# A change to a kernel

A Trainium2 kernel in raw Bass. Each change is traced through the code before it is run; then its result is given, and at the end why.

## The inputs

The reference program's inputs, by name, type and shape:

~~~text
L0_attn_x: float32 [8, 256, 256]
L0_attn_Wq: float32 [256, 2048]
L0_attn_bq: float32 [2048]
L0_attn_Wk: float32 [256, 512]
L0_attn_bk: float32 [512]
L0_attn_Wv: float32 [256, 512]
L0_attn_bv: float32 [512]
L0_attn_Wo: float32 [2048, 256]
L0_attn_bo: float32 [256]
L0_ffn_router_w: float32 [64, 256]
L0_ffn_w1: float32 [64, 96, 256]
L0_ffn_v1: float32 [64, 96, 256]
L0_ffn_w2: float32 [64, 96, 256]
~~~

## The kernel

This version passes the check below. Parts that the changes do not touch are left out, as marked.

~~~python
import concourse.bass as bass
from concourse import mybir
from contextlib import ExitStack, contextmanager
import numpy as np
B, S, D = 8, 256, 256
P = 128
T = B * S
TILES = T // P
KD = D // P
H, DH, KV = 16, 128, 4
G = H // KV
E, F, C = 64, 96, 32
EG = 4
GROUPS = E // EG
ROW = D + E
# ... lines 16 to 18 left out
SCALE = 1.0 / float(np.sqrt(DH))
# ... lines 20 to 22 left out
WORK_PER_BLOCK = KV * (G + 1) + KD + STEPS + 4 + 2
# ... lines 24 to 32 stand in the diff
    def add(self, n=1):
        self.fixed += n
        return self.now()
    def now(self, back=0):
        value = self.fixed - back
        return value if self.turn is None else self.turn + value
# ... lines 39 to 41 left out
        before = [t.fixed for t, _ in rates]
# ... lines 43 to 50 left out
def macaron_kernel(nc, x_in, wq_in, bq_in, wk_in, bk_in, wv_in, bv_in, wo_in, bo_in, router_in, up_in, down_in, out):
    f32, f32r, i32, u32 = mybir.dt.float32, mybir.dt.float32r, mybir.dt.int32, mybir.dt.uint32
    ALU, ACT, AX = mybir.AluOpType, mybir.ActivationFunctionType, mybir.AxisListType
    ds = bass.ds
    table = nc.dram_tensor("token_table", (T + 1, ROW), f32).ap()
    ctx = ExitStack()
    with ctx:
        def sem(name):
            return ctx.enter_context(nc.semaphore(name))
        def sb(stack, name, shape, dt=f32):
# ... lines 61 to 67 stand in the diff
        bk = sb(ctx, "bk", [P, KV])
        bv = sb(ctx, "bv", [P, KV])
# ... lines 70 to 74 left out
        slot_token = sb(ctx, "slot_token", [P, GROUPS])
        slot_index = sb(ctx, "slot_index", [P, GROUPS], u32)
        slot_weight = sb(ctx, "slot_weight", [P, GROUPS])
        held_token = sb(ctx, "held_token", [P, GROUPS])
        last_token = sb(ctx, "last_token", [P, 2])
        limit = sb(ctx, "limit", [1, 1], i32)
        zero_row = sb(ctx, "zero_row", [1, ROW])
        negmax, rowsum, rowinv = (sb(ctx, name, [P, 2, 4]) for name in ("negmax", "rowsum", "rowinv"))
        UP, DOWN = EG * KD * 2 * F, EG * D
        def homes(stack, name, count):
            ups, downs = sb(stack, f"up_{name}", [P, count, UP]), sb(stack, f"down_{name}", [P, count, DOWN])
            return [(ups[:, n, :].rearrange("p (j k f) -> p j k f", j=EG, k=KD), downs[:, n, :].rearrange("p (j d) -> p j d", j=EG),
# ... lines 87 to 138 stand in the diff
            q = [sb(attention, f"q_{n}", [P, 2, G, BT], f32r) for n in ("hi", "lo")]
            k = [sb(attention, f"k_{n}", [P, 2, BT], f32r) for n in ("hi", "lo")]
            v = [sb(attention, f"v_{n}", [P, 4, KV * DH], f32r) for n in ("hi", "lo")]
            probs = sb(attention, "probs", [P, 2, 4, S])
            probsT = [sb(attention, f"probsT_{n}", [P, 2, 2, S], f32r) for n in ("hi", "lo")]
            o = [sb(attention, f"o_{n}", [P, 2, 2, S], f32r) for n in ("hi", "lo")]
            yT = sb(attention, "yT", [P, KD, BT])
        bank = [ctx.enter_context(nc.psum_tensor(f"bank{n}", [P, 512], f32)) for n in range(8)]
        sums_ps = [[bank[4], bank[6], bank[7], bank[3]], [bank[0], bank[1], bank[2], bank[5]]]
# ... lines 148 to 154 stand in the diff
        constants = sem("constants")
        key_raw = sem("key_raw")
        key_ready = sem("key_ready")
        setup_link = sem("setup_link")
        link = sem("dve_link")
        zero_stored = sem("zero_stored")
        xn_ready = sem("xn_ready")
# ... lines 162 to 178 left out
        slot_ready = sem("slot_ready")
        table_written = sem("table_written")
        gathered = [sem(f"gathered{n}") for n in range(RING)]
        slotsT_raw = sem("slotsT_raw")
        slotsT_ready = sem("slotsT_ready")
        up_done = sem("up_done")
        gate_ready = sem("gate_ready")
        hidden_ready = sem("hidden_ready")
        hiddenT_raw = sem("hiddenT_raw")
        hiddenT_ready = sem("hiddenT_ready")
# ... lines 189 to 194 stand in the diff
        sum_free = [sem(f"sum_free{n}") for n in range(2)]
        sum_link = [sem(f"sum_link{n}") for n in range(2)]
        sumT_zeroed = sem("sumT_zeroed")
        sumT_ready = sem("sumT_ready")
        last_token_ready = sem("last_token_ready")
        last_token_raw = sem("last_token_raw")
# ... lines 201 to 217 left out
        y_raw = sem("y_raw")
# ... lines 219 to 242 stand in the diff
                       ("v", 1, 0), ("q", 2, 0), ("q", 3, 0)]
        SCORES_AT = 6
        def fills(n, last):
            if last and n >= 12:
                return []
            kv = (n // 4 + 1) % KV
# ... lines 249 to 252 left out
            tile = {14: 0, 15: 1, 0: 2, 16: 2, 1: 3}.get(n)
# ... lines 254 to 269 stand in the diff
            for n in range(4):
                sp.dma_start(x[:, 4 * n:4 * n + 4, :],
# ... lines 272 to 281 stand in the diff
                sp.dma_start(up_home, up_in[g * P:g * P + P, :].rearrange("p (j k f) -> p j k f", j=EG, k=KD)).then_inc(loaded, 16)
                rows = min(P, GROUPS * F - g * F)
                sp.dma_start(down_home[0:rows], down_in[g * F:g * F + rows, :].rearrange("f (j d) -> f j d", j=EG)).then_inc(loaded, 16)
            def expert_layer(layer):
                rows = table[0:T, :].rearrange("(h p b) e -> h p b e", h=2, p=P)
                for n in range(4):
                    sp.wait_ge(xn_ready, xn_seen.add(4))
                    for half in range(2):
                        sp.dma_start(rows[half, :, 2 * n:2 * n + 2, 0:D],
                                     xn[:, 4 * n + half:4 * n + half + 3:2, :]).then_inc(table_written, 16)
                sp.wait_ge(weights_ready, weights_seen.add())
# ... lines 293 to 325 stand in the diff
            most = nc.sync.value_load(limit[0:1, 0:1], min_val=0, max_val=T)
            with nc.sync.If(most >= T // 2):
                sp.wait_ge(late_final[1], B // 2)
            result = out.rearrange("(b h p) d -> h p b d", h=2, p=P)
            sp.dma_start(result[1], x[:, 1:TILES:2, :]).then_inc(out_stored, 16)
            for m in range(B // 2):
                sp.wait_ge(x_final, B // 2 + m + 1)
                sp.dma_start(result[0, :, 2 * m:2 * m + 2, :], x[:, 4 * m:4 * m + 3:2, :]).then_inc(out_stored, 16)
            sp.wait_ge(out_stored, 16 * (1 + B // 2))
# ... lines 335 to 346 stand in the diff
            scales = Tally(scaled_ready)
            masks, inv, slot_seen = Tally(chosen_ready), Tally(winv_ready), Tally(slot_ready)
            written = Tally(table_written)
            moved, weighed = Tally(slotsT_raw), Tally(weight_ready)
            def expert_layer(layer):
# ... lines 352 to 371 left out
                for g in range(GROUPS):
                    if g >= RING:
                        pool.wait_ge(slotsT_raw, moved.add())
                        pool.wait_ge(weight_ready, weighed.add())
                    nc.gpsimd.indirect_dma_start(
                        out=slots[:, g % RING, :], out_offset=None, in_=table[:, :],
                        in_offset=bass.IndirectOffsetOnAxis(ap=slot_index[:, g:g + 1], axis=0),
# ... lines 379 to 393 stand in the diff
        def _(act):
            xnT_seen, logits_seen, shift_seen = Tally(xnT_raw), Tally(logits_raw), Tally(shifted)
# ... lines 396 to 417 stand in the diff
                if layer == 0:
                    warm(ACT.Exp)
                def copies(i, parity, before=True):
# ... lines 421 to 426 left out
                    nc.scalar.copy(logitsT[:], bank[3 + parity][0:E, :]).then_inc(logitsT_ready, 1)
                def copy_logits(i):
                    act.wait_ge(logits_raw, logits_seen.add())
                    nc.scalar.copy(logits[:, 4 * i:4 * i + 4, :].rearrange("p t e -> p (t e)"),
                                   bank[2][:, 0:4 * E]).then_inc(logits_ready, 1)
# ... lines 432 to 439 stand in the diff
                nc.scalar.activation(expw[:], expw[:], ACT.Exp).then_inc(exps, 1)
# ... lines 441 to 469 stand in the diff
            def take_high(dst, bias=None):
                act.wait_ge(work_ready, work_seen.add())
                src = work_ps[uses[0] % 2]
                uses[0] += 1
                src = src[:] if dst.ndim == 2 else src[:].rearrange("p (h s) -> p h s", h=2)
# ... lines 475 to 497 left out
            def step(n, last=False):
# ... lines 499 to 512 left out
                    output()
# ... lines 514 to 521 stand in the diff
                take_fill(*job)
# ... lines 523 to 533 left out
        def _(dve):
            linked = Tally(link)
# ... lines 536 to 542 stand in the diff
            tie(last)
            logits_seen, key_seen, pairs_seen = Tally(logits_ready), Tally(key_ready), Tally(chosenT_raw)
# ... lines 545 to 553 stand in the diff
                    last = nc.vector.bn_stats(stats[:, a, :], x[:, a, :])
# ... lines 555 to 575 left out
            def moments(a, b):
                for step in moment_steps(a, b):
                    step()
                dve.wait_ge(link, linked.now())
            def normalise(a, b):
# ... lines 581 to 602 stand in the diff
                    for a in range(4 * n, 4 * n + 4):
                        last = nc.vector.max(top8[:, a, :], logits[:, a, :])
# ... lines 605 to 638 left out
                for dst in (slot_token, slot_index):
                    nc.vector.tensor_scalar(dst[:], bank[4][:, 0:GROUPS], -1.0, float(T), ALU.mult, ALU.add).then_inc(slot_ready, 1)
# ... lines 641 to 668 stand in the diff
# ... lines 669 to 674 left out
            def add_early(m):
# ... lines 676 to 685 stand in the diff
# ... lines 686 to 688 left out
# ... lines 689 to 706 stand in the diff
# ... lines 707 to 762 left out
            def step(n, i=None, last=False):
# ... lines 764 to 784 left out
# ... lines 785 to 792 stand in the diff
# ... lines 793 to 816 left out
        def _(pe):
            mm = nc.tensor.matmul
            xn_seen, xnT_seen, logits_taken = Tally(xn_ready), Tally(xnT_ready), Tally(logits_ready)
            chosen_seen, keys_seen = Tally(chosen_ready), Tally(first_ready)
# ... lines 821 to 853 stand in the diff
                def logits_of(n):
                    pe.wait_ge(logitsT_ready, logitsT_seen.add())
                    if logits_taken.now() > 0:
                        pe.wait_ge(logits_ready, logits_taken.now())
# ... lines 858 to 890 left out
                for j in range(EG):
# ... lines 892 to 920 stand in the diff
# ... lines 921 to 935 left out
            def work(*needed):
                back = min([1] + [uses[0] - last_use[what] for what in needed])
                if issued.turn is not None or issued.fixed > back:
                    pe.wait_ge(work_taken, issued.now(back=back))
# ... lines 940 to 942 left out
            def three(dst, w, m, start, stop, shared=False):
# ... lines 944 to 953 stand in the diff
                elif what == "v":
# ... lines 955 to 983 left out
# ... lines 984 to 989 stand in the diff
# ... lines 990 to 1002 left out
            def step(n, last=False):
# ... lines 1004 to 1023 left out
                product.then_inc(work_ready, 1)
# ... lines 1025 to 1038 stand in the diff
                    step(n)
# ... lines 1040 to 1068 left out
~~~

## The check

Each version is built for the chip and then run in the instruction-level simulator with its race detector on. The run must end, and the outputs must be finite and agree with the reference within bounds. A version can fail by a data race, a semaphore race, a deadlock, NaN or inf, wrong values, a read of memory that it has not written, or a refusal by the build. The simulator fills memory that was never written with NaN and refuses most reads of bytes that still belong to an earlier tile.

## Change 1, to the kernel above

~~~diff
--- before.py
+++ after.py
@@ -24,9 +24,10 @@
 CHUNK = 256
 RING = 8
 CHUNKS = T // CHUNK
-PARTS = 4
-PG = GROUPS // PARTS
-SPLITS = KD + 2 + 2
+FIRST = 2 * CHUNK
+MARKS = 4
+PG = FIRST // CHUNK
+PARTS = GROUPS // PG
 class Tally:
     def __init__(self, sem):
         self.sem, self.fixed, self.turn = sem, 0, None
@@ -61,7 +62,7 @@
             return stack.enter_context(nc.sbuf_tensor(name, shape, dt))
         x = sb(ctx, "x", [P, TILES, D])
         ident = sb(ctx, "ident", [P, P])
-        token_of_column = sb(ctx, "token_of_column", [P, CHUNK])
+        token_of_column = sb(ctx, "token_of_column", [P, FIRST])
         quadrant = sb(ctx, "quadrant", [P, EG])
         router_w = sb(ctx, "router_w", [P, KD, E])
         bq = sb(ctx, "bq", [P, H])
@@ -87,52 +88,59 @@
                      sem(f"loaded_{name}{n}")) for n in range(count)]
         with ExitStack() as lent:
             homes_q = homes(lent, "q", 4)
+        with ExitStack() as lent:
+            sb(lent, "place_of_wq_hi", [P, KD, H * DH])
+            wq_raw = sb(lent, "wq_raw", [P, KD, H * DH])
+            sb(lent, "place_of_wk_hi", [P, KD, KV * DH])
+            wk_raw = sb(lent, "wk_raw", [P, KD, KV * DH])
+            sb(lent, "place_of_wv_hi", [P, KD, KV * DH])
+            wv_raw = sb(lent, "wv_raw", [P, KD, KV * DH])
         wq = [sb(ctx, f"wq_{n}", [P, KD, H * DH], f32r) for n in ("hi", "lo")]
         wk = [sb(ctx, f"wk_{n}", [P, KD, KV * DH], f32r) for n in ("hi", "lo")]
         wv = [sb(ctx, f"wv_{n}", [P, KD, KV * DH], f32r) for n in ("hi", "lo")]
         with ExitStack() as lent:
             homes_o = homes(lent, "o", 3)
+        with ExitStack() as lent:
+            sb(lent, "place_of_wo_hi", [P, H, D])
+            wo_raw = sb(lent, "wo_raw", [P, H, D])
         wo = [sb(ctx, f"wo_{n}", [P, H, D], f32r) for n in ("hi", "lo")]
         moe = ExitStack()
         with moe:
-            with ExitStack() as ring:
-                homes_r = homes(ring, "r", 3)
-            with ExitStack() as ring:
-                onehot = sb(ring, "onehot", [P, PARTS, PG, CHUNK], f32r)
-                sb(ring, "rest_of_homes", [P, 3 * (UP + DOWN) - GROUPS * CHUNK])
-                router = ExitStack()
-                with router:
-                    xn = sb(router, "xn", [P, TILES, D])
-                    xnT = sb(router, "xnT", [P, 2, 2, KD, P])
-                    logitsT = sb(router, "logitsT", [E, 4 * P])
-                    logits = sb(router, "logits", [P, TILES, E])
-                    top8 = sb(router, "top8", [P, TILES, 8])
-                    struck = sb(router, "struck", [P, TILES, E])
-                    chosen = sb(router, "chosen", [P, TILES // 2, 2, E])
-                    expw = sb(router, "expw", [P, TILES, E])
-                    wsum = sb(router, "wsum", [P, 2, TILES])
-                    exp8 = sb(router, "exp8", [P, TILES, 8])
-                    key_i32 = sb(router, "key_i32", [P, T // 2], i32)
-                    key_of_column = sb(router, "key_of_column", [P, T // 2])
-                    keys = sb(router, "keys", [P, T // 2])
-                    best = sb(router, "best", [P, C])
-                    merged = sb(router, "merged", [E, 2 * C])
-                    slot_keys = sb(router, "slot_keys", [E, C])
-                    pieces = [sb(router, f"piece{n}", [P, 2048]) for n in range(3)]
-                experts = ExitStack()
-                with experts:
-                    slots = sb(experts, "slots", [P, RING, ROW])
-                    slotsT = sb(experts, "slotsT", [P, 2, KD, P])
-                    gate = sb(experts, "gate", [P, 2, F])
-                    hidden = sb(experts, "hidden", [P, 2, F])
-                    hiddenT = sb(experts, "hiddenT", [F, 2, P])
-                    weight4 = sb(experts, "weight4", [P, 2, EG])
-                    y_parts = sb(experts, "y_parts", [P, GROUPS, 2, D], f32r)
-                    with ExitStack() as ring:
-                        homes_e = homes(ring, "e", 3)
-                    sumT = sb(experts, "sumT", [P, KD, T])
-                    wo_piece = sb(experts, "wo_piece", [P, 2048])
-                    sb(experts, "rest_of_homes_e", [P, 3 * (UP + DOWN) - KD * T - 2048])
+            homes_r = homes(moe, "r", 4)
+            with ExitStack() as lent:
+                homes_s = homes(lent, "s", 1)
+                slots = sb(lent, "slots", [P, RING, ROW])
+            with ExitStack() as lent:
+                sumT = sb(lent, "sumT", [P, KD, T])
+            router = ExitStack()
+            with router:
+                sb(router, "place_of_home_s_", [P, UP + DOWN])
+                xn = sb(router, "xn", [P, TILES, D])
+                xnT = sb(router, "xnT", [P, 2, 2, KD, P])
+                logitsT = sb(router, "logitsT", [E, 4 * P])
+                logits = sb(router, "logits", [P, TILES, E])
+                top8 = sb(router, "top8", [P, TILES, 8])
+                struck = sb(router, "struck", [P, TILES, E])
+                chosen = sb(router, "chosen", [P, TILES // 2, 2, E])
+                expw = sb(router, "expw", [P, TILES, E])
+                wsum = sb(router, "wsum", [P, 2, TILES])
+                exp8 = sb(router, "exp8", [P, TILES, 8])
+                key_i32 = sb(router, "key_i32", [P, T // 2], i32)
+                key_of_column = sb(router, "key_of_column", [P, T // 2])
+                keys = sb(router, "keys", [P, T // 2])
+                best = sb(router, "best", [P, C])
+                merged = sb(router, "merged", [E, 2 * C])
+                slot_keys = sb(router, "slot_keys", [E, C])
+            experts = ExitStack()
+            with experts:
+                sb(experts, "place_of_home_s_and_slots", [P, UP + DOWN + RING * ROW])
+                onehot = sb(experts, "onehot", [P, MARKS, FIRST], f32r)
+                slotsT = sb(experts, "slotsT", [P, 2, KD, P])
+                gate = sb(experts, "gate", [P, 2, F])
+                hidden = sb(experts, "hidden", [P, 2, F])
+                hiddenT = sb(experts, "hiddenT", [F, 2, P])
+                weight4 = sb(experts, "weight4", [P, 2, EG])
+                y_parts = sb(experts, "y_parts", [P, GROUPS, 2, D], f32r)
         with ExitStack() as attention:
             xn4 = sb(attention, "xn4", [P, 4, D])
             xT = [sb(attention, f"xT_{n}", [P, KD, BT], f32r) for n in ("hi", "lo")]
@@ -148,7 +156,7 @@
         scores_ps, probsT_ps, work_ps, out_ps = bank[0:2], bank[2:4], bank[4:6], bank[6:8]
         x_loaded = [sem(f"x_loaded{n}") for n in range(4)]
         small_loaded = sem("small_loaded")
-        piece_loaded = [sem(f"piece_loaded{n}") for n in range(5)]
+        wk_loaded, wq_loaded, wv_loaded, wo_loaded = (sem(f"{name}_loaded") for name in ("wk", "wq", "wv", "wo"))
         weights_high = sem("weights_high")
         weights_split = sem("weights_split")
         bq_scaled = sem("bq_scaled")
@@ -189,6 +197,8 @@
         down_done = sem("down_done")
         weight_ready = sem("weight_ready")
         y_high = sem("y_high")
+        marked = sem("marked")
+        summed = sem("summed")
         down_free = sem("down_free")
         onehot_free = [sem(f"onehot_free{n}") for n in range(2)]
         onehot_ready = [sem(f"onehot_ready{n}") for n in range(2)]
@@ -219,24 +229,27 @@
         yT_ready = sem("yT_ready")
         y_ready = sem("y_ready")
         attention_done = sem("attention_done")
-        layer_homes = [homes_r + homes_o + homes_e + homes_r + homes_o[:1] + homes_r,
-                       homes_q + homes_r + homes_o + homes_e + homes_q[:3]]
-        AHEAD = [len(homes_r + homes_o), len(homes_q + homes_r + homes_o)]
-        last_of_e = [max(g for g in range(GROUPS) if layer_homes[layer][g] in homes_e) for layer in range(2)]
+        layer_homes = [homes_r + homes_q + homes_o + homes_s + homes_r,
+                       homes_q + homes_r + homes_s + homes_o + homes_q]
+        AHEAD = GROUPS - 4
+        done_with_s = [homes_[:AHEAD].index(homes_s[0]) + 1 for homes_ in layer_homes]
+        done_with_q = layer_homes[0].index(homes_q[-1]) + 1
+        done_with_o = layer_homes[0].index(homes_o[-1]) + 1
         def home(layer, g):
             return layer_homes[layer][g]
         def loads_before(layer, g):
             place = home(layer, g)[2]
             return sum(home(l, n)[2] is place for l in range(2) for n in range(GROUPS) if (l, n) <= (layer, g))
-        def halves(t, n):
-            return [w[:, n * H // 2:(n + 1) * H // 2, :] for w in t]
-        splits = [(pieces[kd][:], wq_in[kd * P:kd * P + P, :], [(pieces[kd][:], *[w[:, kd, :] for w in wq])], SCALE) for kd in range(KD)]
-        both = pieces[2][:].rearrange("p (w k n) -> p w k n", w=2, k=KD)
-        splits.append((None, None, [(both[:, n], *[w[:] for w in t]) for n, t in enumerate((wk, wv))], 1.0))
-        wide = wo_piece[:].rearrange("p (h d) -> p h d", d=D)
-        for n in range(2):
-            splits.append((wide, wo_in[n * T // 2:(n + 1) * T // 2, :].rearrange("(h p) d -> p h d", p=P),
-                           [(wide, *halves(wo, n))], 1.0))
+        def heads_of(t, kv):
+            return t[:, :, G * kv * DH:G * (kv + 1) * DH]
+        def rows_of(t, kv):
+            return t[:, G * kv:G * (kv + 1), :]
+        splits = [(wk_loaded, wk_raw[:], [w[:] for w in wk], 1.0),
+                  (wq_loaded, heads_of(wq_raw, 0), [heads_of(w, 0) for w in wq], SCALE),
+                  (wv_loaded, wv_raw[:], [w[:] for w in wv], 1.0)]
+        splits += [(wq_loaded, heads_of(wq_raw, kv), [heads_of(w, kv) for w in wq], SCALE) for kv in range(1, KV)]
+        splits += [(wo_loaded, rows_of(wo_raw, kv), [rows_of(w, kv) for w in wo], 1.0) for kv in range(KV)]
+        Q_SPLIT, O_SPLIT = [2, 4, 5, 6], [7, 8, 9, 10]
         def place(n):
             return n // 4 % KV, n % 4 // 2, n % 2
         first_fills = [("xT", 0, 0), ("xT", 1, 0), ("k", 0, 0), ("q", 0, 0), ("q", 1, 0), ("v", 0, 0),
@@ -254,16 +267,15 @@
             if tile is not None:
                 more.append(("v", tile, 0))
             return more
-        def each_chunk(engine, most, run):
-            def two(pair):
-                for n in range(2):
-                    c = pair * 2 + n
-                    with engine.If(most >= c * CHUNK):
-                        run(c, bank[n])
-            two(0)
-            with engine.If(most >= 2 * CHUNK):
+        def each_chunk(engine, most, run, before=None):
+            with engine.If(most >= FIRST):
+                if before:
+                    before()
                 with engine.Fori(1, CHUNKS // 2) as pair:
-                    two(pair)
+                    for n in range(2):
+                        c = pair * 2 + n
+                        with engine.If(most >= c * CHUNK):
+                            run(c, bank[6 + n])
         block = ctx.enter_context(nc.Block())
         @block.sync
         def _(sp):
@@ -272,10 +284,6 @@
                              x_in[512 * n:512 * n + 512, :].rearrange("(a p) d -> p a d", p=P)).then_inc(x_loaded[n], 16)
             for dst, src in ((router_w, router_in), (bq, bq_in), (bk, bk_in), (bv, bv_in), (bo, bo_in)):
                 sp.dma_start(dst[:], src).then_inc(small_loaded, 16)
-            for n in range(KD):
-                sp.dma_start(splits[n][0], splits[n][1]).then_inc(piece_loaded[n], 16)
-            for n, src in enumerate((wk_in, wv_in)):
-                sp.dma_start(both[:, n], src.rearrange("(k p) n -> p k n", p=P)).then_inc(piece_loaded[2], 16)
             xn_seen, weights_seen, downs_seen = Tally(xn_ready), Tally(weights_ready), Tally(down_done)
             def load(layer, g):
                 up_home, down_home, loaded = home(layer, g)
@@ -293,33 +301,29 @@
                 for half in range(2):
                     sp.dma_start(rows[half, :, :, D:ROW],
                                  expw[:, half:TILES:2, :]).then_inc(table_written, 16)
-                sp.wait_ge(slot_ready, 2 * layer + 2)
-                if layer == 0:
-                    sp.wait_ge(weights_split, 4)
                 sp.wait_ge(gathered[3], 16 * (GROUPS // RING * layer + 1))
-                groups, loads = ((5, 4), (2, 1))[layer]
                 before = downs_seen.now()
-                for g in range(AHEAD[layer], GROUPS):
+                for g in range(AHEAD, GROUPS):
                     earlier = [n for n in range(g) if home(layer, n) is home(layer, g)]
-                    after = max([(g - AHEAD[layer]) * groups // loads] + [n + 1 for n in earlier])
-                    if after:
-                        sp.wait_ge(down_done, before + after)
-                    if layer == 0 and g == GROUPS - 3:
-                        assert earlier[-1] >= last_of_e[0]
-                        sp.dma_start(splits[3][0], splits[3][1]).then_inc(piece_loaded[3], 16)
+                    sp.wait_ge(down_done, before + earlier[-1] + 1)
                     load(layer, g)
                 downs_seen.add(GROUPS)
-            for g in range(AHEAD[0]):
+            for g in range(AHEAD):
                 load(0, g)
             expert_layer(0)
-            sp.wait_ge(weights_split, 5)
-            sp.dma_start(splits[4][0], splits[4][1]).then_inc(piece_loaded[4], 16)
+            sp.wait_ge(down_done, done_with_q)
+            sp.dma_start(wk_raw[:], wk_in.rearrange("(k p) n -> p k n", p=P)).then_inc(wk_loaded, 16)
+            for n in range(KD):
+                sp.dma_start(wq_raw[:, n, :], wq_in[n * P:n * P + P, :]).then_inc(wq_loaded, 16)
+            sp.dma_start(wv_raw[:], wv_in.rearrange("(k p) n -> p k n", p=P)).then_inc(wv_loaded, 16)
+            sp.wait_ge(down_done, done_with_o)
+            sp.dma_start(wo_raw[:], wo_in.rearrange("(h p) d -> p h d", p=P)).then_inc(wo_loaded, 16)
             sp.wait_ge(work_ready, len(first_fills) + len(fills(0, False)) + 1 + (BLOCKS - 1) * (WORK_PER_BLOCK - 2)
                        + sum(len(fills(n, True)) + 1 for n in range(1, 11)) + len(fills(11, True)))
             for g in range(len(homes_q)):
                 load(1, g)
             sp.wait_ge(attention_done, 1)
-            for g in range(len(homes_q), AHEAD[1]):
+            for g in range(len(homes_q), AHEAD):
                 load(1, g)
             expert_layer(1)
             sp.wait_ge(limit_ready, 2)
@@ -335,12 +339,12 @@
         @block.gpsimd
         def _(pool):
             nc.gpsimd.memset(ident[:], 0.0).then_inc(setup_link, 1)
-            nc.gpsimd.iota(key_i32[:, 0:CHUNK], pattern=[[1, CHUNK]], base=0, channel_multiplier=0).then_inc(setup_link, 1)
+            nc.gpsimd.iota(key_i32[:, 0:FIRST], pattern=[[1, FIRST]], base=0, channel_multiplier=0).then_inc(setup_link, 1)
             nc.gpsimd.memset(zero_row[:], 0.0).then_inc(setup_link, 1)
             pool.wait_ge(setup_link, 3)
             nc.gpsimd.affine_select(out=ident[:], in_=ident[:], compare_op=ALU.not_equal, fill=1.0, base=0,
                                     pattern=[[-1, P]], channel_multiplier=1).then_inc(constants, 1)
-            nc.gpsimd.tensor_copy(token_of_column[:], key_i32[:, 0:CHUNK]).then_inc(constants, 1)
+            nc.gpsimd.tensor_copy(token_of_column[:], key_i32[:, 0:FIRST]).then_inc(constants, 1)
             pool.wait_ge(constants, 2)
             pool.dma_start(table[T:T + 1, :], zero_row[0:1, :]).then_inc(zero_stored, 16)
             raw, tops, exp_seen = Tally(key_raw), Tally(top8_ready), Tally(exps)
@@ -379,15 +383,11 @@
                     ).then_inc(gathered[g % RING], 16)
                 moved.add(RING)
                 weighed.add(RING)
-                pool.wait_ge(down_done, GROUPS * layer + last_of_e[layer] + 1)
-                nc.gpsimd.memset(sumT[:], 0.0).then_inc(sumT_zeroed, 1)
-            def split_low(n):
-                for m, (whole, hi, lo) in enumerate(splits[n][2]):
-                    pool.wait_ge(weights_high, sum(len(p[2]) for p in splits[:n]) + m + 1)
-                    nc.gpsimd.tensor_tensor(lo, whole, hi.bitcast(f32), ALU.subtract).then_inc(weights_split, 1)
+                pool.wait_ge(slotsT_raw, GROUPS * (layer + 1))
+                pool.wait_ge(weight_ready, GROUPS * (layer + 1))
+                pool.wait_ge(down_done, GROUPS * layer + done_with_s[layer])
+                nc.gpsimd.memset(sumT[:, :, FIRST:T], 0.0).then_inc(sumT_zeroed, 1)
             expert_layer(0)
-            for n in range(3, 5):
-                split_low(n)
             pool.wait_ge(attention_done, 1)
             expert_layer(1)
         @block.scalar
@@ -396,22 +396,23 @@
             logitsT_seen = Tally(logitsT_raw)
             sT_seen, up_seen, hT_seen, down_seen = Tally(slotsT_raw), Tally(up_done), Tally(hiddenT_raw), Tally(down_done)
             weight_seen = Tally(weight_ready)
-            def slot_step(s, parity, nxt, cur, prev):
-                if prev:
-                    act.wait_ge(hiddenT_raw, hT_seen.add())
-                    nc.scalar.copy(hiddenT[:, 1 - parity, :], bank[5 - parity][0:F, 0:P]).then_inc(hiddenT_ready, 1)
-                if nxt:
+            def slot_step(s, parity):
+                if s + 1 < GROUPS:
                     act.wait_ge(slotsT_raw, sT_seen.add())
                     nc.scalar.copy(slotsT[:, 1 - parity, :, :].rearrange("p k t -> p (k t)"),
-                                   bank[1 - parity][:, 0:KD * P]).then_inc(slotsT_ready, 1)
-                if cur:
+                                   bank[0][:, 0:KD * P]).then_inc(slotsT_ready, 1)
+                if s > 0:
+                    act.wait_ge(hiddenT_raw, hT_seen.add())
+                    nc.scalar.copy(hiddenT[:, 1 - parity, :],
+                                   bank[2][0:F, 0:P]).then_inc(hiddenT_ready, 1)
+                if s < GROUPS:
                     act.wait_ge(up_done, up_seen.add())
-                    nc.scalar.activation(gate[:, parity, :], bank[2 + parity][:, 0:F], ACT.Silu).then_inc(gate_ready, 1)
-                if prev:
+                    nc.scalar.activation(gate[:, parity, :], bank[1][:, 0:F], ACT.Silu).then_inc(gate_ready, 1)
+                if s > 0:
                     act.wait_ge(weight_ready, weight_seen.add())
                     act.wait_ge(down_done, down_seen.add())
-                    nc.scalar.activation(y_parts[:, ds(s - 1, 1), 0, :].rearrange("p a d -> p (a d)"), bank[7 - parity][:, 0:D],
-                                         ACT.Identity, scale=slot_weight[:, ds(s - 1, 1)]).then_inc(y_high, 1)
+                    nc.scalar.activation(y_parts[:, s - 1, 0, :], bank[3][:, 0:D],
+                                         ACT.Identity, scale=slot_weight[:, s - 1:s]).then_inc(y_high, 1)
             def warm(function):
                 nc.scalar.activation(warmed[:], bo[:, 0:1], function)
             def expert_layer(layer):
@@ -432,8 +433,6 @@
                 for i in range(4):
                     copies(i, i % 2, i > 0)
                 copy_logits(3)
-                if layer == 0:
-                    split_high(2)
                 act.wait_ge(shifted8, layer + 1)
                 nc.scalar.activation(exp8[:], exp8[:], ACT.Exp).then_inc(exps, 1)
                 act.wait_ge(shifted, shift_seen.add())
@@ -441,29 +440,27 @@
                 warm(ACT.Silu)
                 act.wait_ge(slotsT_raw, sT_seen.add())
                 nc.scalar.copy(slotsT[:, 0, :, :].rearrange("p k t -> p (k t)"), bank[0][:, 0:KD * P]).then_inc(slotsT_ready, 1)
-                slot_step(0, 0, True, True, False)
-                for s in range(1, GROUPS + 1):
-                    slot_step(s, s % 2, s < GROUPS - 1, s < GROUPS, True)
-                if layer == 0:
-                    split_high(3)
+                for s in range(GROUPS + 1):
+                    slot_step(s, s % 2)
+                act.wait_ge(summed, GROUPS * (layer + 1))
+                nc.scalar.copy(sumT[:, 0, 0:FIRST], bank[4][:])
                 act.wait_ge(limit_ready, layer + 1)
                 act.wait_ge(sumT_zeroed, layer + 1)
                 most = nc.scalar.value_load(limit[0:1, 0:1], min_val=0, max_val=T)
                 def keep(c, sums):
-                    act.wait_ge(onehot_free[layer], c * PARTS + 2 * PARTS)
-                    nc.scalar.copy(sumT[:, :, c * CHUNK:c * CHUNK + CHUNK] if isinstance(c, int) else
-                                   sumT[:, :, ds(c * CHUNK, CHUNK)],
+                    act.wait_ge(onehot_free[layer], (c - 1) * PARTS + MARKS)
+                    nc.scalar.copy(sumT[:, :, ds(c * CHUNK, CHUNK)],
                                    sums[:].rearrange("p (k t) -> p k t", k=KD)).then_inc(sum_free[layer], 1)
                 each_chunk(nc.scalar, most, keep)
                 nc.scalar.drain().then_inc(sumT_ready, 1)
             def split_high(n):
-                act.wait_ge(piece_loaded[n], 16 * (2 if splits[n][0] is None else 1))
-                for whole, hi, _ in splits[n][2]:
-                    nc.scalar.activation(hi, whole, ACT.Copy, scale=splits[n][3]).then_inc(weights_high, 1)
-            for n in range(2):
-                split_high(n)
+                loaded, raw, (hi, _), scale = splits[n]
+                act.wait_ge(loaded, 16 * (KD if loaded is wq_loaded else 1))
+                nc.scalar.activation(hi, raw, ACT.Copy, scale=scale).then_inc(weights_high, 1)
             act.wait_ge(small_loaded, 80)
             expert_layer(0)
+            for n in range(len(splits)):
+                split_high(n)
             work_seen, pT_seen = Tally(work_ready), Tally(probsT_raw)
             scores_seen, max_seen, y_seen = Tally(scores_ready), Tally(negmax_ready), Tally(y_raw)
             uses = [0]
@@ -514,8 +511,6 @@
                 take_high(o[0][:, n % 2, :, :], bv[:, kv:kv + 1])
                 if n == STEPS:
                     uses[0] += 2
-            split_high(4)
-            act.wait_ge(small_loaded, 80)
             act.wait_ge(bq_scaled, 1)
             warm(ACT.Exp)
             for n, job in enumerate(first_fills):
@@ -536,7 +531,7 @@
             def tie(ins):
                 ins.then_inc(link, 1)
                 dve.wait_ge(link, linked.add())
-            nc.vector.sem_inc(down_free, 2)
+            nc.vector.sem_inc(down_free, 1)
             tie(nc.vector.memset(quadrant[:], 0.0))
             for j in range(EG):
                 last = nc.vector.memset(quadrant[32 * j:32 * j + 32, j:j + 1], 1.0)
@@ -545,9 +540,8 @@
             slot_seen, gates_seen = Tally(slot_raw), Tally(gate_ready)
             high_seen, sums_seen = Tally(y_high), Tally(sums_raw)
             for layer in range(2):
-                nc.vector.sem_inc(onehot_free[layer], PARTS)
+                nc.vector.sem_inc(onehot_free[layer], MARKS)
                 nc.vector.sem_inc(sum_free[layer], 2)
-                nc.vector.sem_inc(sum_link[layer], 1)
             arrived = [Tally(s) for s in gathered]
             def spread(tiles):
                 for a in tiles:
@@ -581,22 +575,24 @@
                 for a in range(a, b):
                     nc.vector.tensor_scalar(xn[:, a, :], x[:, a, :], mean[:, a:a + 1], rstd[:, a:a + 1],
                                             ALU.subtract, ALU.mult).then_inc(xn_ready, 1)
-            def slot_step(s, parity, u, cur, prev):
-                if cur:
+            def slot_step(layer, s, parity):
+                if s < GROUPS:
+                    u = s % RING
                     dve.wait_ge(gathered[u], arrived[u].add(16))
-                    tie(nc.vector.tensor_tensor(weight4[:, parity, :], slots[:, u, ds(s + D, EG, step=GROUPS)],
-                                                quadrant[:], ALU.mult))
-                    nc.vector.tensor_reduce(slot_weight[:, ds(s, 1)], weight4[:, parity, :], AX.X, ALU.add).then_inc(weight_ready, 1)
+                    tie(nc.vector.tensor_tensor(weight4[:, parity, :], slots[:, u, s + D:ROW:GROUPS], quadrant[:], ALU.mult))
+                    nc.vector.tensor_reduce(slot_weight[:, s:s + 1], weight4[:, parity, :], AX.X, ALU.add).then_inc(weight_ready, 1)
+                    if s >= MARKS:
+                        dve.wait_ge(summed, GROUPS * layer + s - MARKS + 1)
+                    nc.vector.tensor_scalar(onehot[:, s % MARKS, :], token_of_column[:], slot_token[:, s:s + 1], None,
+                                            ALU.is_equal).then_inc(marked, 1)
                     dve.wait_ge(gate_ready, gates_seen.add())
-                    nc.vector.tensor_tensor(hidden[:, parity, :], gate[:, parity, :], bank[2 + parity][:, F:2 * F],
+                    nc.vector.tensor_tensor(hidden[:, parity, :], gate[:, parity, :], bank[1][:, F:2 * F],
                                             ALU.mult).then_inc(hidden_ready, 1)
-                if prev:
+                if s > 0:
                     dve.wait_ge(y_high, high_seen.add())
                     nc.vector.scalar_tensor_tensor(
-                        y_parts[:, ds(s - 1, 1), 1, :].rearrange("p a d -> p (a d)"), bank[7 - parity][:, 0:D],
-                        slot_weight[:, ds(s - 1, 1)],
-                        y_parts[:, ds(s - 1, 1), 0, :].rearrange("p a d -> p (a d)").bitcast(f32),
-                        ALU.mult, ALU.subtract).then_inc(down_free, 1)
+                        y_parts[:, s - 1, 1, :], bank[3][:, 0:D], slot_weight[:, s - 1:s],
+                        y_parts[:, s - 1, 0, :].bitcast(f32), ALU.mult, ALU.subtract).then_inc(down_free, 1)
             def expert_layer(layer):
                 for n in range(4):
                     dve.wait_ge(logits_ready, logits_seen.add())
@@ -641,28 +637,31 @@
                 dve.wait_ge(slot_ready, 2 * layer + 2)
                 tie(nc.vector.scalar_tensor_tensor(held_token[:], slot_token[:], float(T), slot_token[:], ALU.is_lt, ALU.mult))
                 nc.vector.tensor_reduce(last_token[:, 0:1], held_token[:], AX.X, ALU.max).then_inc(last_token_ready, 1)
-                if layer == 0:
-                    split_low(2)
-                slot_step(0, 0, 0, True, False)
+                slot_step(layer, 0, 0)
                 dve.wait_ge(last_token_raw, layer + 1)
-                tie(nc.vector.reduce_max(last_token[0:1, 1:2], bank[5][0:1, 0:P], AX.X))
+                tie(nc.vector.reduce_max(last_token[0:1, 1:2], bank[6][0:1, 0:P], AX.X))
                 nc.vector.tensor_copy(limit[:], last_token[0:1, 1:2]).then_inc(limit_ready, 1)
                 for s in range(1, GROUPS + 1):
-                    slot_step(s, s % 2, s % RING, s < GROUPS, True)
+                    slot_step(layer, s, s % 2)
+                dve.wait_ge(summed, GROUPS * (layer + 1))
+                nc.vector.tensor_copy(sumT[:, 1, 0:FIRST], bank[5][:]).then_inc(sumT_ready, 1)
                 dve.wait_ge(limit_ready, layer + 1)
                 most = nc.vector.value_load(limit[0:1, 0:1], min_val=0, max_val=T)
+                def beyond_first():
+                    nc.vector.tensor_scalar(slot_token[:], slot_token[:], -float(FIRST), None, ALU.add).then_inc(sum_link[layer], 1)
                 def mark(c, _):
-                    dve.wait_ge(sum_link[layer], c + 1)
+                    dve.wait_ge(sum_link[layer], c - 1)
                     for part in range(PARTS):
-                        dve.wait_ge(onehot_free[layer], c * PARTS + part + 1)
+                        dve.wait_ge(onehot_free[layer], (c - 2) * PARTS + part + 1)
                         nc.vector.tensor_tensor(
-                            onehot[:, part, :, :], token_of_column[:].unsqueeze(1).to_broadcast([P, PG, CHUNK]),
+                            onehot[:, part % MARKS, :].rearrange("p (g t) -> p g t", g=PG),
+                            token_of_column[:, 0:CHUNK].unsqueeze(1).to_broadcast([P, PG, CHUNK]),
                             slot_token[:, PG * part:PG * part + PG].unsqueeze(2).to_broadcast([P, PG, CHUNK]),
                             ALU.is_equal).then_inc(onehot_ready[layer], 1)
-                    dve.wait_ge(onehot_ready[layer], c * PARTS + PARTS)
+                    dve.wait_ge(onehot_ready[layer], (c - 1) * PARTS)
                     nc.vector.tensor_scalar(slot_token[:], slot_token[:], -float(CHUNK), None,
                                             ALU.add).then_inc(sum_link[layer], 1)
-                each_chunk(nc.vector, most, mark)
+                each_chunk(nc.vector, most, mark, beyond_first)
                 with nc.vector.If(most >= T // 2):
                     for m in range(B // 2):
                         dve.wait_ge(late_raw[layer], m + 1)
@@ -676,10 +675,9 @@
                 dve.wait_ge(sums_raw, sums_seen.add())
                 add_sums(0, m).then_inc(x_final, 1)
             def split_low(n):
-                dve.wait_ge(weights_high, sum(len(p[2]) for p in splits[:n + 1]))
-                for whole, hi, lo in splits[n][2]:
-                    nc.vector.scalar_tensor_tensor(lo, whole, splits[n][3], hi.bitcast(f32), ALU.mult,
-                                                   ALU.subtract).then_inc(weights_split, 1)
+                _, raw, (hi, lo), scale = splits[n]
+                dve.wait_ge(weights_high, n + 1)
+                nc.vector.scalar_tensor_tensor(lo, raw, scale, hi.bitcast(f32), ALU.mult, ALU.subtract).then_inc(weights_split, 1)
             def first_keys(n):
                 return slot_keys[:, 8 * n:8 * n + 8]
             for n in range(2):
@@ -689,18 +687,17 @@
                 tie(last)
                 moments(8 * n, 8 * n + 8)
                 normalise(8 * n, 8 * n + 8)
-            for n in range(KD):
-                split_low(n)
             expert_layer(0)
             spread(range(1, TILES, 2))
             add_early(0)
             dve.wait_ge(x_final, 1)
             tie(spread((0, 2)))
             moments(0, 4)
-            between = [lambda m=m: add_early(m) for m in range(1, 4)]
+            between = [lambda: split_low(2)] + [lambda m=m: add_early(m) for m in range(1, 4)]
             between.append(lambda: dve.wait_ge(x_final, 4))
             between += [lambda a=a: spread((a, a + 2)) for a in (4, 8)]
             between.append(lambda: tie(spread((12, 14))))
+            between += [lambda n=n: split_low(n) for n in range(3, len(splits))]
             between += moment_steps(4, TILES)
             dve.wait_ge(small_loaded, 80)
             nc.vector.tensor_scalar(bq[:], bq[:], SCALE, None, ALU.mult).then_inc(bq_scaled, 1)
@@ -785,8 +782,9 @@
                 take_low(*[t[:, n % 2, :, :] for t in o], bv[:, kv:kv + 1])
                 if n == STEPS:
                     output(i)
-            dve.wait_ge(weights_split, SPLITS - 2)
             normalise_tokens(0)
+            for n in range(2):
+                split_low(n)
             for n, job in enumerate(first_fills):
                 take_fill(*job)
                 if n == SCORES_AT - 1:
@@ -821,33 +819,47 @@
             arrived = [Tally(s) for s in gathered]
             sT_seen, hidden_seen, hT_seen = Tally(slotsT_ready), Tally(hidden_ready), Tally(hiddenT_ready)
             free_seen, logitsT_seen = Tally(down_free), Tally(logitsT_ready)
-            def transpose_slots(s, parity, u):
+            def transpose_slots(s, u):
                 pe.wait_ge(gathered[u], arrived[u].add(16))
                 for kd in range(KD):
-                    last = nc.tensor.transpose(bank[parity][:, kd * P:kd * P + P],
+                    last = nc.tensor.transpose(bank[0][:, kd * P:kd * P + P],
                                                slots[:, u, kd * P:kd * P + P], ident[:])
                 last.then_inc(slotsT_raw, 1)
-            def slot_step(layer, s, parity, nxt, cur, prev):
-                if prev:
+            def sum_slots(layer, s):
+                pe.wait_ge(marked, GROUPS * layer + s + 1)
+                pe.wait_ge(down_free, GROUPS * layer + s + 2)
+                for low in range(2):
+                    for kd in range(KD):
+                        last = mm(bank[4 + kd][:], y_parts[:, s, low, kd * P:kd * P + P], onehot[:, s % MARKS, :],
+                                  start=s == low == 0, stop=s == GROUPS - 1 and low == 1, skip_group_check=True)
+                last.then_inc(summed, 1)
+            def slot_step(layer, s, parity):
+                if s < GROUPS:
+                    pe.wait_ge(slotsT_ready, sT_seen.add())
+                if s + 1 < GROUPS:
+                    transpose_slots(s + 1, (s + 1) % RING)
+                if s >= 3:
+                    sum_slots(layer, s - 3)
+                if s > 0:
                     pe.wait_ge(hidden_ready, hidden_seen.add())
-                    nc.tensor.transpose(bank[5 - parity][0:F, 0:P], hidden[:, 1 - parity, :], ident[:]).then_inc(hiddenT_raw, 1)
-                if nxt:
-                    transpose_slots(s + 1, 1 - parity, (s + 1) % RING)
-                if cur:
-                    pe.wait_ge(slotsT_ready, sT_seen.add())
+                    nc.tensor.transpose(bank[2][0:F, 0:P], hidden[:, 1 - parity, :],
+                                        ident[:]).then_inc(hiddenT_raw, 1)
+                if s < GROUPS:
                     up_home, _, loaded = home(layer, s)
                     pe.wait_ge(loaded, 32 * loads_before(layer, s))
                     for kd in range(KD):
                         for j in range(EG):
-                            last = mm(bank[2 + parity][32 * j:32 * j + 32, 0:2 * F], slotsT[:, parity, kd, 32 * j:32 * j + 32],
+                            last = mm(bank[1][32 * j:32 * j + 32, 0:2 * F],
+                                      slotsT[:, parity, kd, 32 * j:32 * j + 32],
                                       up_home[:, j, kd, :], start=kd == 0, stop=kd == KD - 1, tile_position=(0, 32 * j))
                     last.then_inc(up_done, 1)
-                if prev:
+                if s > 0:
                     pe.wait_ge(hiddenT_ready, hT_seen.add())
                     down_home = home(layer, s - 1)[1]
                     pe.wait_ge(down_free, free_seen.add())
                     for j in range(EG):
-                        last = mm(bank[7 - parity][32 * j:32 * j + 32, 0:D], hiddenT[:, 1 - parity, 32 * j:32 * j + 32],
+                        last = mm(bank[3][32 * j:32 * j + 32, 0:D],
+                                  hiddenT[:, 1 - parity, 32 * j:32 * j + 32],
                                   down_home[0:F, j, :], start=True, stop=True, tile_position=(0, 32 * j))
                     last.then_inc(down_done, 1)
             def expert_layer(layer):
@@ -892,29 +904,31 @@
                     last = mm(bank[4][32 * j:32 * j + 32, 0:GROUPS], slot_keys[:], ident[0:E, GROUPS * j:GROUPS * j + GROUPS],
                               start=True, stop=True, tile_position=(0, 32 * j))
                 last.then_inc(slot_raw, 1)
-                transpose_slots(0, 0, 0)
+                transpose_slots(0, 0)
                 for s in range(GROUPS + 1):
-                    slot_step(layer, s, s % 2, s < GROUPS - 1, s < GROUPS, s > 0)
+                    slot_step(layer, s, s % 2)
                     if s == 0:
                         pe.wait_ge(last_token_ready, layer + 1)
-                        nc.tensor.transpose(bank[5][0:1, 0:P], last_token[:, 0:1], ident[:]).then_inc(last_token_raw, 1)
-                pe.wait_ge(down_free, free_seen.now() + 2)
+                        nc.tensor.transpose(bank[6][0:1, 0:P], last_token[:, 0:1], ident[:]).then_inc(last_token_raw, 1)
+                for s in range(GROUPS - 2, GROUPS):
+                    sum_slots(layer, s)
                 pe.wait_ge(limit_ready, layer + 1)
                 most = nc.tensor.value_load(limit[0:1, 0:1], min_val=0, max_val=T)
                 def sum_chunk(c, sums):
-                    pe.wait_ge(sum_free[layer], c + 1)
+                    pe.wait_ge(sum_free[layer], c - 1)
                     for part in range(PARTS):
-                        pe.wait_ge(onehot_ready[layer], c * PARTS + part + 1)
+                        pe.wait_ge(onehot_ready[layer], (c - 2) * PARTS + part + 1)
                         for g in range(PG):
                             for low in range(2):
                                 for kd in range(KD):
                                     last = mm(sums[:, kd * CHUNK:kd * CHUNK + CHUNK],
-                                              y_parts[:, PG * part + g, low, kd * P:kd * P + P], onehot[:, part, g, :],
+                                              y_parts[:, PG * part + g, low, kd * P:kd * P + P],
+                                              onehot[:, part % MARKS, g * CHUNK:g * CHUNK + CHUNK],
                                               start=part == g == low == kd == 0,
                                               stop=low == 1 and PG * part + g == GROUPS - 1, skip_group_check=True)
                         last.then_inc(onehot_free[layer], 1)
                 each_chunk(nc.tensor, most, sum_chunk)
-                pe.wait_ge(sumT_ready, layer + 1)
+                pe.wait_ge(sumT_ready, 2 * (layer + 1))
                 columns = sumT[:].rearrange("p k (h s b) -> p k h b s", h=2, b=B)
                 def back(half, signal):
                     for m in range(B // 2):
@@ -944,10 +958,16 @@
                 mm(dst, w[0], m[0], start=start, stop=False, skip_group_check=shared)
                 mm(dst, w[0], m[1], start=False, stop=False, skip_group_check=shared)
                 return mm(dst, w[1], m[0], start=False, stop=stop, skip_group_check=shared)
+            split_seen = [0]
+            def split_by(count):
+                if count > split_seen[0]:
+                    pe.wait_ge(weights_split, count)
+                    split_seen[0] = count
             def on_chip(what):
                 pe.wait_ge(work_taken, issued.now(back=uses[0] - last_use[what]))
             def project(what, n, kv, *needed):
                 ps = work(*needed)
+                split_by(1 if what == "k" else 3 if what == "v" else Q_SPLIT[kv] if what == "q" else 0)
                 if what == "xT":
                     for t in range(4):
                         last = nc.tensor.transpose(ps[:, t * P:t * P + P], xn4[:, t, n * P:n * P + P], ident[:])
@@ -984,6 +1004,7 @@
             def output_product(n):
                 kv, bb, hp = place(n)
                 on_chip("o")
+                split_by(O_SPLIT[kv])
                 for d in range(KD):
                     for head in range(2):
                         last = three(out_ps[d][:, bb * S:bb * S + S], [a[:, G * kv + 2 * hp + head, d * P:d * P + P] for a in wo],
@@ -1025,14 +1046,12 @@
                 last_use["o"] = uses[0]
                 if n == STEPS:
                     output()
-            pe.wait_ge(weights_split, SPLITS - 2)
             pe.wait_ge(xn4_ready, xn4_seen.add())
             for n, job in enumerate(first_fills):
                 if n == SCORES_AT:
                     scores(0)
                 project(*job, *(["xT"] if n == KD else []))
             pe.wait_ge(x_final, B // 2)
-            pe.wait_ge(weights_split, SPLITS)
             step(0)
             for i in range(BLOCKS - 1):
                 for n in range(1, STEPS + 1):
~~~

### Trace

1. The hunks in order.
   - Constants: `FIRST`=512, `MARKS`=4, `PG`=2, `PARTS`=8. `token_of_column` grows to 512 columns.
   - SBUF layout: raw weights land in the places of the lo halves. Homes become r4, q4, o3, s1; `slots` and `sumT` share one region; `onehot` is [P,4,512].
   - Semaphores: per-weight loaded semaphores, `marked`, `summed`. Home order, split list and `each_chunk` (banks 6 and 7, c from 2) change.
   - SP: weight DMAs move after `down_done` thresholds.
   - Pool: longer iota; part memset of `sumT`; its splits go.
   - ACT, DVE, PE: single banks 0 to 3 in `slot_step`; the first 512 tokens accumulate in banks 4 and 5; weight splits are later and PE waits through `split_by`.

2. Places, in floats per partition. UP=1536, DOWN=1024, so a home is 2560. `homes_q` is 10240, exactly wq (8192) plus wk (2048). `wq_raw` at 4096..8192 is wq lo; `wk_raw` and `wv_raw` likewise fall on their lo. `homes_o` is 7680, inside wo's 8192. Moe is now 10240+16520=26760 by `y_parts`, against 27272 before; `token_of_column` adds 256. The total shrinks.

3. Do raw DMAs hit live homes? Layer 0 is r0-3, q0-3, o0-2, s, r0-3. `done_with_q`=8 and `done_with_o`=11, and SP waits `down_done` for each before the loads. Group 7's down product follows its up product on PE, and the Trainium skill (TensorE: Matmul & The Clock Gate) states that matmuls complete in program order. Closed.

4. Late loads: AHEAD=12, g=12..15. Layer 0 reuses r0..r3 after `down_done` 1..4; layer 1 reuses q0..q3 after 17..20. The removed `slot_ready` wait guarded homes over router buffers; `place_of_home_s_` now keeps them disjoint.

5. `sumT` covers 0..4096, counted after r; home s is 0..2560 and slots 2560..5120. Pool clears 512..2048 and 2560..4096 after `slotsT_raw` 16, `weight_ready` 16 and `down_done` 12 (layer 1: 25), so every reader is done. ACT writes 0..512 and DVE 2048..2560 after `summed` 16, both inside home s. No overlap with the memset.

6. `onehot` lies at 5120..7168, over the end of `xn` and part of `xnT`. The first mark follows `gathered[0]`, hence stored table rows and chosen slots. `xnT`'s matmuls precede the slot matmul. `y_parts` at 8328 covers old router scratch; group 0's part follows `down_done`. Closed.

7. Bank reuse. Bank 0: PE at s waits `slotsT_ready` s+1 before transposing s+1. Bank 1: up(s) follows `hidden_ready` for s-1, which follows gate. Bank 2: transpose follows the `hiddenT_ready` taken a step earlier. Bank 3: down at step s waits `down_free` s; the initial 1 plus s-1 evacuations gives exactly s. ACT and DVE readers of banks 1 and 3 are serialised by `gate_ready` and `y_high`.

8. Is there a cycle among marks, sums and downs? At s=4 DVE waits `summed` 1. PE does `sum_slots(0)` at step 3, needing `marked` 1 and `down_free` 2, both available from DVE step 1. At s=15 DVE waits 12; PE step 14 runs `sum_slots(11)`, giving 12. Steps 3..16 sum 0..13 and the tail sums 14 and 15. The last waits `down_free` 17 = 1+16; layer 1 asks 33 = 1+32. No cycle.

9. Accumulation: `start=s == low == 0` opens bank 4 for kd 0 and bank 5 for kd 1, once each. Each group fills one 512-column bank. The other products go elsewhere and the last-token transpose moved to bank 6, so nothing clears those bits. Bank 4's slot keys are read by DVE before `marked`. Legal and complete.

10. Chunk loop. `beyond_first` subtracts 512 and lifts `sum_link` to 1; c=2 waits 1, c=3 waits 2, c=7 waits 6. `onehot_free` starts at 4: c=2 part 4 waits 5, one PE release; c=3 part 0 waits 9, five releases, the last reader of slot 0. PE waits `onehot_ready` 1..8 at c=2 and 41..48 at c=7. ACT at c=2 waits 12=4+8. `sum_free` waits 1, 2, then 3 after one keep. If `most` is below 512 the Pool zeros stand.

11. Completion: `sumT_ready` target 2 needs both the DVE copy and ACT's drain; layer 1 needs 4. The Trainium skill (PSUM — Partial Sum Buffer) says that a drain waits for the engine to go fully idle, so ACT's unsignalled copy of bank 4 is covered. `back` may then rewrite banks 4, 6, 7, 3.

12. Splits. Order is wk, q0, v, q1, q2, q3, o0..o3, giving `Q_SPLIT` [2,4,5,6] and `O_SPLIT` [7..10]. ACT increments `weights_high` once each; DVE waits n+1 and overwrites raw in place elementwise. wq waits 32, the full count of two DMAs. Operands are fp32 in SBUF, legal.

13. Can PE starve on a split? PE's v fill, job 5, waits 3; `split_low(2)` is the first of `between`. DVE's fill 5 would block were nothing popped earlier. The popping lines are left out, as is the rate for splits 3 to 10. No printed line shows a cycle.

14. Attention overlays: `q` lo and `k` now cover `sumT` (10240..14336 from moe start). Their writers wait for `work_ready`, raised by PE products after all `back` reads. Layer 1 `xn` now lies at 12800..16896, over `k` and `v`; formerly 7680..11776, over `q` lo and `k`. The lines that time its writes against the last v reads are left out.

15. Weighing: the counts, banks and places on the printed lines all balance. The riskiest new access is the shared home s, slots and `sumT` region, closed by Pool's three waits and by `summed`. Remaining risk is an unseen hang in `between`, or an unseen race of layer 1 `xn` with `v`. The forecast is a pass.

Verdict before the run: it passes the check (chance of passing: 75 in 100).

### Result

The version passed the check. It also gave the right result on a Trainium2 chip.

## Why change 1 passed

A near version failed with a data race:

~~~text
RaceCondition: Single-core race (core 0)
WRITE(xn) without proper synchronization with prior op READ(zero_row) that updates zero_stored to 16, but this WRITE only waited on zero_stored >= 0. The prior op is SDMA packets on SWDGE queue 0 (qPoolDynamic) engines 0,1,2,3,4,5,6,7,8,9,10,11,12,13,14,15 (#0 on engine 0).
Prior Instruction I-210 :  PL DMACopy wait:S[constants]>=2 out=[dt.float32@token_table_set+655360:[[20, 16], [1, 1], [1, 20]]] in=[dt.float32@zero_row_set:[[320, 1], [20, 16], [1, 20]]] queue=qPoolDynamic mode=Copy oob_is_err=True cce_op=AluOpType.bypass single_packet=False ant_dge_precooked=False  update:S[zero_stored]+=16
[cut]
~~~

From that version to this one (the hunks that bear on the fault; 9 others are left out):

~~~diff
--- before.py
+++ after.py
@@ -80,4 +80,5 @@
         last_token = sb(ctx, "last_token", [P, 2])
         limit = sb(ctx, "limit", [1, 1], i32)
+        zero_row = sb(ctx, "zero_row", [1, ROW])
         negmax, rowsum, rowinv = (sb(ctx, name, [P, 2, 4]) for name in ("negmax", "rowsum", "rowinv"))
         UP, DOWN = EG * KD * 2 * F, EG * D
@@ -110,7 +111,4 @@
                 homes_s = homes(lent, "s", 1)
                 slots = sb(lent, "slots", [P, RING, ROW])
-            with ExitStack() as lent:
-                sb(lent, "place_of_home_s", [P, UP + DOWN])
-                zero_row = sb(lent, "zero_row", [1, ROW])
             with ExitStack() as lent:
                 sumT = sb(lent, "sumT", [P, KD, T])
~~~

The layout was the easiest place to break it. Change 1 sets `xn` behind `place_of_home_s_`, so `xn` starts 2560 floats past `homes_r`. `zero_row = sb(ctx, "zero_row", [1, ROW])` has bytes of its own, which keeps the Pool-issued DMA's source apart from `xn`.

The near version lent `zero_row` a place behind `place_of_home_s`, also 2560 floats past `homes_r`. On partition 0 its 320 floats were the first 320 of `xn`. Pool issues `pool.dma_start(table[T:T + 1, :], zero_row[0:1, :])`, which signals `zero_stored`. The printed `normalise` writes `xn` with no wait on `zero_stored`. The message says exactly this: WRITE(xn) against READ(zero_row), with only `zero_stored >= 0` waited on. The deciding rule, from the message, is that a compute instruction which overwrites the source of a DMA that another engine issued must be synchronized with that DMA's completion, for example by a wait on it. The DMA skill page agrees that only the full 16 means a DMA is finished.

The two versions also differ in nine hunks that are left out. The message names only `xn` and `zero_row`, so what those hunks prevent, if anything, is not shown here.

The trace in hindsight. The forecast was right. Steps 5, 7, 8 and 10 carried it: their waits and counts recount correctly. The near version's hazard was missed: steps 2 and 6 map the overlays but never ask what source a pending DMA reads beneath `xn`.

Step 14 is false in "`q` lo and `k` now cover `sumT`": with 512 for the unprinted `BT`, `v` hi starts at 13312 and covers 13312..14336 too.

Step 6 rests on left-out lines for "hence stored table rows"; steps 13 and 14 left the popping of `between` and the timing of layer 1 `xn` open. The passes settle that the run ends and that the race detector found nothing on its run; the chip result was right, but that alone does not prove the order.

To carry over. When a layout change moves a buffer, list the sources of DMAs still in flight that share its bytes, and check that the new writer waits for their completion or that the source has bytes of its own.
